# A change to a kernel

A Trainium2 kernel in raw Bass. Each change is traced through the code before it is run; then its result is given, and at the end why.

## The inputs

The reference program's inputs, by name, type and shape:

~~~text
x: float32 [8, 1024, 256]
adj: int32 [8, 1024, 1024]
L0_gnn_ln1_g: float32 [256]
L0_gnn_ln1_b: float32 [256]
L0_gnn_ln2_g: float32 [256]
L0_gnn_ln2_b: float32 [256]
L0_gnn_wq: float32 [256, 256]
L0_gnn_bq: float32 [256]
L0_gnn_wk: float32 [256, 256]
L0_gnn_bk: float32 [256]
L0_gnn_wv: float32 [256, 256]
L0_gnn_bv: float32 [256]
L0_gnn_wo: float32 [256, 256]
L0_gnn_bo: float32 [256]
L0_gnn_w1: float32 [256, 1024]
L0_gnn_b1: float32 [1024]
L0_gnn_w2: float32 [1024, 256]
L0_gnn_b2: float32 [256]
L1_gnn_Wd: float32 [256, 1024]
L1_gnn_bd: float32 [256]
L1_gnn_Wri: float32 [256, 256]
L1_gnn_bri: float32 [256]
L1_gnn_Wrh: float32 [256, 256]
L1_gnn_brh: float32 [256]
L1_gnn_Wzi: float32 [256, 256]
L1_gnn_bzi: float32 [256]
L1_gnn_Wzh: float32 [256, 256]
L1_gnn_bzh: float32 [256]
L1_gnn_Wni: float32 [256, 256]
L1_gnn_bni: float32 [256]
L1_gnn_Wnh: float32 [256, 256]
L1_gnn_bnh: float32 [256]
L1_gnn_gamma: float32 [256]
L1_gnn_beta: float32 [256]
~~~

## The kernel

This version passes the check below. Parts that the changes do not touch are left out, as marked.

~~~python
from contextlib import ExitStack
import numpy as np
import concourse.bass as bass
from concourse import mybir
ALU = mybir.AluOpType
ACT = mybir.ActivationFunctionType
F32 = mybir.dt.float32
F32R = mybir.dt.float32r
I32 = mybir.dt.int32
P = 128
NEG = -1.0e30
BIG = 3.0e38
LN_EPS = 1e-5
AGG_EPS = 1e-8
HI, LO = 0, 1
class PsumPlan:
    def __init__(self):
        self.place, self.uses = {}, {}
    def add(self, key, unit):
        self.uses[unit] = self.uses.get(unit, 0) + 1
        self.place[key] = (unit, self.uses[unit])
def gated_graph_layers(nc, x, adj, adj_t, ln1_g, ln1_b, ln2_g, ln2_b, wq, bq, wk, bk, wv, bv, wo, bo, w1, b1,
                       w2, b2, wd_t, bd, wri_t, bri, wrh_t, brh, wzi_t, bzi, wzh_t, bzh, wni_t, bni, wnh_t, bnh,
                       gamma, beta, out):
    NBATCH, S, D = x.shape
    HEADS = 8
    HD = D // HEADS
    TT = S // P
    KD = D // P
    NBLK = S // 512
# ... lines 31 to 33 left out
    KA = LABELS * KD
    SLOTS = TT * HEADS
    UNITS = SLOTS // 4
    QSCALE = float(1.0 / np.sqrt(HD))
    plan = PsumPlan()
# ... lines 39 to 47 stand in the diff
        plan.add(("s", s), f"R{s % 2}")
        for i in range(2):
            plan.add(("t", s, i), f"T{i}")
    for u in range(UNITS):
# ... lines 52 to 59 stand in the diff
    for c in range(TT // 2):
        for m in range(FM):
            plan.add(("w1", c, m), f"R{m % 2}")
        for t in (2 * c, 2 * c + 1):
            plan.add(("w2", t), "VM"[t % 2])
    for blk in range(NBLK):
# ... lines 66 to 71 left out
    for c in range(TT // 2):
        for m in range(KD):
            plan.add(("wd", c, m), "VM"[m])
        for t in (2 * c, 2 * c + 1):
            plan.add(("rz", t), "V")
# ... lines 77 to 83 stand in the diff
        splits[key] = len(splits)
    ctx = ExitStack()
    with ctx:
        def sb(name, shape, dt):
            return ctx.enter_context(nc.sbuf_tensor(name, shape, dt))
        def sem(name):
            return ctx.enter_context(nc.semaphore(name))
# ... lines 91 to 94 left out
        act_t = sb("act_t", [P, 2, KD, S], F32R)
        xin = sb("xin", [P, TT, D], F32)
        x1 = sb("x1", [P, TT, D], F32)
# ... lines 98 to 101 left out
        ones = sb("ones", [P, P], F32R)
        rows = sb("rows", [P, 3 * D], F32R)
        gamma_b = sb("gamma_b", [P, D], F32)
        beta_b = sb("beta_b", [P, D], F32)
        stats = sb("stats", [P, TT, 6], F32)
# ... lines 107 to 113 stand in the diff
        winv = sb("winv", [P, TT, LABELS], F32)
        adj_i = sb("adj_i", [P, 2, S], I32)
        edge = sb("edge", [P, LABELS * D], F32)
        with ExitStack() as a:
            pt = a.enter_context(nc.sbuf_tensor("pt", [P, 2, 4, TT, P], F32))
            vtok = a.enter_context(nc.sbuf_tensor("vtok", [P, TT, D], F32))
            prob = a.enter_context(nc.sbuf_tensor("prob", [P, 2, S], F32))
            bias = a.enter_context(nc.sbuf_tensor("bias", [P, 2, S], F32))
# ... lines 122 to 128 stand in the diff
            hid_r = a.enter_context(nc.sbuf_tensor("hid_r", [P, TT, 2, D + 2], F32R))
            out_t = a.enter_context(nc.sbuf_tensor("out_t", [P, 2, KD, 256], F32R))
            tn = a.enter_context(nc.sbuf_tensor("tn", [P, 2, D], F32))
            cand = a.enter_context(nc.sbuf_tensor("cand", [P, 2, D], F32))
        attn_end = ctx.enter_context(nc.sbuf_tensor("phase_area", [P, 2 * 4 * TT * P + 3 * 2048 + 512], F32))
# ... lines 134 to 136 left out
        def room(key):
            return unit_at[plan.place[key][0]]
        o = 0
        w_at = {}
# ... lines 141 to 148 left out
        kstack = shared_late[0:3 * HD, 0:HEADS * S].rearrange("p (h s) -> p h s", h=HEADS)
# ... lines 150 to 154 left out
        col = {}
        for i, (name, k) in enumerate((("bq", KD), ("bk", KD), ("g1", KD), ("b1n", KD), ("g2", KD), ("b2n", KD),
                                       ("b1", FM), ("bd", KD))):
            at = sum(k_ for _, k_ in (("bq", KD), ("bk", KD), ("g1", KD), ("b1n", KD), ("g2", KD), ("b2n", KD),
# ... lines 159 to 161 left out
        row_o, row_2 = rows[32:34, 0:D], rows[32:34, D:2 * D]
        row_ni, row_nh = rows[64:66, 0:D], rows[64:66, D:2 * D]
        late_d = nc.dram_tensor("late_weights", [P, 2, LATE], F32).ap()
        qk_d = nc.dram_tensor("qk_parts_d", [2, 2, D, S], F32).ap()
        full = {u: sem(f"full_{u}") for u in unit_at}
# ... lines 167 to 179 stand in the diff
        pool_step = sem("pool_step")
        bias_ready = sem("bias_ready")
        scored = sem("scored")
        ot_hi = sem("ot_hi")
        hid_parts = sem("hid_parts")
        ht_hi = sem("ht_hi")
        mask_ready = sem("mask_ready")
        w_ready = sem("w_ready")
        agg_hi = sem("agg_hi")
        tanh_done = sem("tanh_done")
# ... lines 190 to 197 stand in the diff
        w_split = sem("w_split")
        w_aux = sem("w_aux")
        rows_in = sem("rows_in")
        late_out = sem("late_out")
        w_ident = sem("w_ident")
        def full_of(eng, key):
            unit, n = plan.place[key]
            eng.wait_ge(full[unit], n)
        def free_of(eng, key):
            unit, n = plan.place[key]
            eng.wait_ge(free[unit], n)
        def unit_clear(eng, key):
            unit, n = plan.place[key]
            if n > 1:
                eng.wait_ge(free[unit], n - 1)
        def full_sem(key):
            return full[plan.place[key][0]]
        def free_sem(key):
            return free[plan.place[key][0]]
        raw = pt[:, :, :, :, :].rearrange("p a b c d -> p (a b c d)")
        with nc.Block() as block:
            @block.sync
            def _(sp):
# ... lines 221 to 242 left out
                for pair in ((wri_t, wzi_t), (wrh_t, wzh_t), (wni_t,), (wnh_t,)):
                    n = len(pair) * D
                    dst = raw[:, o:o + KD * n].rearrange("p (k n) -> p k n", k=KD)
# ... lines 246 to 249 left out
                parts = act_t[0:1, :, :, :].rearrange("p h k s -> p h (k s)").bitcast(F32)
# ... lines 251 to 255 left out
                sp.dma_start(late_d, late.bitcast(F32)).then_inc(late_out, 16)
                sp.wait_ge(rows_in, 16 * 6)
                sp.wait_ge(late_out, 16)
            @block.vector
            def _(dve):
                dve.wait_ge(w_in, 16 * 6)
                dve.tensor_copy(weights[:, HI, :], raw[:, 0:WP]).then_inc(w_split, 1)
                dve.wait_ge(w_split, 1)
                dve.tensor_tensor(weights[:, LO, :], raw[:, 0:WP], weights[:, HI, :].bitcast(F32), ALU.subtract).then_inc(w_split, 1)
# ... lines 265 to 267 left out
                parts = act_t[0:1, :, :, :].rearrange("p h k s -> p h (k s)")
                dve.tensor_scalar(col["bq"], col["bq"], QSCALE, None, ALU.mult).then_inc(w_aux, 1)
                dve.wait_ge(w_aux, 16 * 19 + 1)
                dve.tensor_tensor(x1row[:, 0:2 * D], x1row[:, 0:2 * D], xrow[:, 0:2 * D], ALU.add).then_inc(w_aux, 1)
                dve.wait_ge(w_aux, 16 * 19 + 2)
                dve.tensor_copy(parts[:, HI, 0:7 * D], x1row[:, 0:7 * D]).then_inc(dve_step, 1)
                dve.wait_ge(dve_step, 1)
                dve.tensor_tensor(parts[:, LO, 0:7 * D], x1row[:, 0:7 * D], parts[:, HI, 0:7 * D].bitcast(F32),
                                  ALU.subtract).then_inc(w_aux, 1)
                dve.wait_ge(w_in2, 16 * 7)
                dve.tensor_copy(late[:, HI, :], raw[:, 0:LATE]).then_inc(w_split, 1)
                dve.wait_ge(w_split, 3)
                dve.tensor_tensor(late[:, LO, :], raw[:, 0:LATE], late[:, HI, :].bitcast(F32), ALU.subtract).then_inc(w_split, 1)
# ... lines 281 to 287 stand in the diff
                                   pattern=[[-1, P]], channel_multiplier=1).then_inc(w_ident, 1)
        with nc.Fori(0, NBATCH) as b:
            nc.all_engine_barrier()
            for s_ in batch_sems:
                nc.sync.sem_clear(s_)
            nc.all_engine_barrier()
            with nc.Block() as block:
                x_b = x[b].rearrange("(t p) d -> p t d", p=P)
                adj_b = adj[b].rearrange("(t p) k -> t p k", p=P)
                adjt_b = adj_t[b].rearrange("(n p) (t m) -> t p n m", p=P, m=P)
                out_b = out[b].rearrange("(t p) d -> t p d", p=P)
# ... lines 299 to 317 stand in the diff
                                         ).then_inc(qs_in[t % 2], 16)
                    load_queries(0)
                    load_queries(1)
                    for t in range(2, TT):
                        sp.wait_ge(bias_ready, t - 1)
                        sp.dma_start(adj_i[:, t % 2, :], adj_b[t]).then_inc(adj_in[t % 2], 16)
                        full_of(sp, ("s", HEADS * (t - 1) - 1))
                        load_queries(t)
                    for t in range(2):
                        sp.wait_ge(bias_ready, TT - 1 + t)
                        sp.dma_start(adj_i[:, t, :].rearrange("p (n m) -> p n m", m=P), adjt_b[t]).then_inc(adj_in[t], 16)
                    full_of(sp, ("s", SLOTS - 1))
                    for part in (HI, LO):
                        sp.dma_start(late[:, part, :].bitcast(F32), late_d[:, part, :]).then_inc(late_in, 16)
                    for t in range(2, TT):
                        sp.wait_ge(mask_ready, LABELS * (t - 1))
                        sp.dma_start(adj_i[:, t % 2, :].rearrange("p (n m) -> p n m", m=P), adjt_b[t]).then_inc(adj_in[t % 2], 16)
                    for t in range(TT):
                        sp.wait_ge(y_ready, t + 1)
                        sp.dma_start(out_b[t], x1[:, t, :]).then_inc(y_out, 16)
                    sp.wait_ge(y_out, 16 * TT)
                @block.gpsimd
                def _(pool):
                    steps = [0]
                    def link(ins):
# ... lines 343 to 348 stand in the diff
                            pool.wait_ge(scored, HEADS * (t - 1))
                        if t >= 1:
                            pool.wait_ge(bias_ready, t)
                        pool.tensor_scalar(bias[:, t % 2, :], adj_i[:, t % 2, :], 0.0, NEG, ALU.is_le, ALU.mult)
                        link(pool.tensor_scalar(edge[:, :], adj_i[:, t % 2, :], 1.0, None, ALU.mult))
# ... lines 354 to 361 stand in the diff
                        pool.tensor_tensor(hid_r[:, t, LO, 0:D], x1[:, t, :], hid_r[:, t, HI, 0:D].bitcast(F32),
                                           ALU.subtract).then_inc(hid_parts, 1)
                    def blend(t):
                        pool.wait_ge(tanh_done, t + 1)
# ... lines 366 to 371 stand in the diff
                    pool.wait_ge(pool_step, steps[0])
                    link(pool.memset(hid_r[:, :, HI, D:D + 1].bitcast(F32), 1.0))
                    for t in range(TT):
# ... lines 375 to 403 stand in the diff
                    for s in range(SLOTS + 8):
                        if s < SLOTS:
                            act.wait_ge(scored, s + 1)
                            if s >= 2:
                                full_of(act, ("t", s - 2, 1))
                            act.activation(prob[:, s % 2, :], room(("s", s)), ACT.Exp, bias=negmax[:, s:s + 1], scale=-1.0,
                                           accum_out=rowsum[:, s:s + 1]).then_inc(free_sem(("s", s)), 1)
                        if 1 <= s <= SLOTS:
                            u, h = divmod(s - 1, 4)
                            full_of(act, ("t", s - 1, 1))
                            if u >= 2:
# ... lines 415 to 430 stand in the diff
                    for c in range(TT // 2):
                        for m in range(FM):
                            to_tmp(("w1", c, m), ACT.Gelu, 256, bias=col["b1"][:, m:m + 1])
                    for blk in range(NBLK):
                        for k in range(KD):
# ... lines 436 to 438 left out
                    def scale_agg(t, i):
# ... lines 440 to 442 left out
                        for e in range(2):
                            d = 2 * i + e
                            ins = act.activation(agg_s[:, d * D:(d + 1) * D], room(("agg", t, i))[:, 512 * e:512 * e + D],
                                                 ACT.Copy, scale=winv[:, t, d:d + 1])
                        ins.then_inc(free_sem(("agg", t, i)), 1)
                    def agg_high(t):
                        c = t // 2
                        for i in range(2):
# ... lines 451 to 453 left out
                            act.activation(wide[:, HI, 4 * i:4 * i + 4, (t % 2) * P:(t % 2 + 1) * P],
                                           room(("at", t, i)).rearrange("p (k m) -> p k m", m=P), ACT.Copy).then_inc(agg_hi, 1)
# ... lines 456 to 458 left out
                    def gru(t):
                        full_of(act, ("rz", t))
                        if t >= 2:
                            act.wait_ge(gru_out, t - 1)
                        act.activation(gates[:, t % 2, :], room(("rz", t)), ACT.Sigmoid).then_inc(free_sem(("rz", t)), 1)
# ... lines 464 to 471 left out
                            dense(t // 2 - 1)
                        if t >= 3 and t % 2 == 1:
                            gru(t - 3)
                            gru(t - 2)
                    agg_high(TT - 1)
# ... lines 477 to 483 stand in the diff
                    def link(ins):
# ... lines 485 to 499 stand in the diff
                    def split(key, n, hi, lo):
                        j = splits[key]
                        free_of(dve, key)
# ... lines 503 to 510 stand in the diff
                            normalise(z[:, i, :], xin, 4 * blk + i, z_ready)
# ... lines 512 to 520 stand in the diff
                        dve.wait_ge(bias_ready, t + 1)
                        dve.tensor_tensor_reduce(room(("s", s)), room(("s", s)), bias[:, t % 2, :], -1.0, BIG, ALU.add,
                                                 ALU.min, negmax[:, s:s + 1]).then_inc(scored, 1)
                    def out_low(u):
                        dve.wait_ge(ot_hi, u + 1)
                        dve.tensor_tensor(act_t[:, LO, u % 2, (u // 2) * P:(u // 2 + 1) * P], room(("ot", u))[:, 0:P],
                                          act_t[:, HI, u % 2, (u // 2) * P:(u // 2 + 1) * P].bitcast(F32),
                                          ALU.subtract).then_inc(free_sem(("ot", u)), 1)
                    score(0)
                    score(1)
                    for s in range(SLOTS + 8):
                        if s + 2 < SLOTS:
                            score(s + 2)
                        if s < SLOTS:
                            u, h = divmod(s, 4)
                            full_of(dve, ("t", s, 0))
                            if u >= 2:
# ... lines 538 to 562 stand in the diff
                            split(("z2", blk, k), 512, n2_t[:, HI, k, blk * 512:(blk + 1) * 512],
                                  n2_t[:, LO, k, blk * 512:(blk + 1) * 512])
                    for c in range(TT // 2):
                        for m in range(FM):
                            split(("w1", c, m), 256, wide[:, HI, m, :], wide[:, LO, m, :])
                        for t in (2 * c, 2 * c + 1):
                            full_of(dve, ("w2", t))
                            dve.tensor_tensor(x1[:, t, :], room(("w2", t))[:, 0:D], x1[:, t, :], ALU.add).then_inc(free_sem(("w2", t)), 1)
                    def masks(t, labels=range(4)):
                        dve.wait_ge(adj_in[t % 2], 16 * (TT // 2 + t // 2 + 1))
# ... lines 573 to 580 left out
                    for blk in range(NBLK):
                        for k in range(KD):
                            dve.wait_ge(ht_hi, blk * KD + k + 1)
                            dve.tensor_tensor(act_t[:, LO, k, blk * 512:(blk + 1) * 512], room(("ht", blk, k)),
                                              act_t[:, HI, k, blk * 512:(blk + 1) * 512].bitcast(F32),
                                              ALU.subtract).then_inc(free_sem(("ht", blk, k)), 1)
                    def weight(t, i):
# ... lines 588 to 591 left out
                        dve.reciprocal(w, w).then_inc(w_ready, 1)
                    def agg_low(t):
                        for i in range(2):
                            dve.wait_ge(agg_hi, 2 * t + i + 1)
                            dve.tensor_tensor(wide[:, LO, 4 * i:4 * i + 4, (t % 2) * P:(t % 2 + 1) * P],
                                              room(("at", t, i)).rearrange("p (k m) -> p k m", m=P),
                                              wide[:, HI, 4 * i:4 * i + 4, (t % 2) * P:(t % 2 + 1) * P].bitcast(F32),
                                              ALU.subtract).then_inc(free_sem(("at", t, i)), 1)
                    def dense(c):
                        for m in range(KD):
                            split(("wd", c, m), 256, out_t[:, HI, m, :], out_t[:, LO, m, :])
                    def gru(t):
                        free_of(dve, ("rz", t))
                        full_of(dve, ("n", t))
                        if t >= 2:
# ... lines 607 to 612 stand in the diff
                            agg_low(t - 1)
                        if t + 1 < TT:
                            masks(t + 1, (0, 1))
                        weight(t, 1)
                        if t + 1 < TT:
                            masks(t + 1, (2, 3))
                        if t >= 2 and t % 2 == 0:
                            dense(t // 2 - 1)
# ... lines 621 to 634 stand in the diff
                        pe.matmul(dst, lhs[HI], rhs[HI], start=first, stop=False)
                        pe.matmul(dst, lhs[HI], rhs[LO], start=False, stop=False)
                        return pe.matmul(dst, lhs[LO], rhs[HI], start=False, stop=last)
                    def parts(ap, *at):
                        return [ap[(slice(None), part) + at] for part in (HI, LO)]
                    def turn_rows(name, src, blk, ready):
                        for k in range(KD):
                            unit_clear(pe, (name, blk, k))
                        for i in range(4):
                            ready(i)
                            for k in range(KD):
                                ins = pe.transpose(room((name, blk, k))[:, i * P:(i + 1) * P], src(i)[:, k * P:(k + 1) * P], ident[:, :])
                                if i == 3:
# ... lines 648 to 663 stand in the diff
                        pe.matmul(room(key)[:, 0:D], ones[0:2, :], row_v, start=True, stop=False)
                        for k in range(KD):
                            ins = mm3(room(key)[:, 0:D], parts(act_t, k, slice(t * P, (t + 1) * P)), parts(w_at["v"], k), False,
                                      k == KD - 1)
                        ins.then_inc(full_sem(key), 1)
                    def scores(s):
# ... lines 670 to 676 stand in the diff
                            ins = pe.matmul(room(("s", s))[:, i * 512:(i + 1) * 512], qstack[:, t % 2, h, :],
                                            kstack[:, h, i * 512:(i + 1) * 512], start=True, stop=True)
                        ins.then_inc(full_sem(("s", s)), 1)
                    def turn_probs(s):
                        free_of(pe, ("s", s))
                        for i in range(2):
                            unit_clear(pe, ("t", s, i))
                            for k in range(4):
# ... lines 685 to 704 stand in the diff
                        pe.transpose(room(("otok", u))[:, 0:P], ots[:, u % 2, :], ident[:, :]).then_inc(full_sem(("otok", u)), 1)
                    def turn_back(u):
# ... lines 707 to 734 stand in the diff
                        for m in range(FM):
                            key = ("w1", c, m)
                            unit_clear(pe, key)
                            for k in range(KD):
                                pe.wait_ge(split_done, splits["z2", c // 2, k] + 1)
                                ins = mm3(room(key)[:, 0:256], parts(w_at["1"], k, slice(m * P, (m + 1) * P)),
                                          parts(n2_t, k, slice(c * 256, (c + 1) * 256)), k == 0, k == KD - 1)
                            ins.then_inc(full_sem(key), 1)
                        for t in (2 * c, 2 * c + 1):
# ... lines 744 to 746 left out
                            for m in range(FM):
                                pe.wait_ge(split_done, splits["w1", c, m] + 1)
                                ins = mm3(room(key)[:, 0:D], parts(wide, m, slice((t % 2) * P, (t % 2 + 1) * P)),
                                          parts(w_at["2"], m), False, m == FM - 1)
                            ins.then_inc(full_sem(key), 1)
                    for blk in range(NBLK):
                        turn_rows("ht", lambda i: x1[:, 4 * blk + i, :], blk, lambda i: free_of(pe, ("w2", 4 * blk + i)))
                    def aggregate(t, i):
                        key = ("agg", t, i)
                        unit_clear(pe, key)
                        pe.wait_ge(hid_parts, TT)
                        for e in range(2):
                            d = 2 * i + e
                            pe.wait_ge(mask_ready, LABELS * t + d + 1)
                            for k in range(TT):
                                pe.matmul(room(key)[:, 512 * e:512 * e + D + 2], mask[:, d, k, :], hid_r[:, k, HI, :],
                                          start=(k == 0), stop=False)
                                ins = pe.matmul(room(key)[:, 512 * e:512 * e + D + 2], mask[:, d, k, :], hid_r[:, k, LO, :],
                                                start=False, stop=(k == TT - 1))
                        ins.then_inc(full_sem(key), 1)
                    def turn_agg(t):
                        for i in range(2):
                            unit_clear(pe, ("at", t, i))
                            free_of(pe, ("agg", t, i))
                            for k in range(4):
                                ins = pe.transpose(room(("at", t, i))[:, k * P:(k + 1) * P],
                                                   agg_s[:, (4 * i + k) * P:(4 * i + k + 1) * P], ident[:, :])
                            ins.then_inc(full_sem(("at", t, i)), 1)
                    def dense(c):
                        for m in range(KD):
# ... lines 777 to 781 left out
                            for k in range(KA):
                                ins = mm3(room(key)[:, 0:256], parts(w_at["d"], k, slice(m * P, (m + 1) * P)),
                                          parts(wide, k), k == 0, k == KA - 1)
                            ins.then_inc(full_sem(key), 1)
                    def gru(t):
# ... lines 787 to 793 left out
                        dst = room(("rz", t))
                        pe.matmul(dst, ones[0:2, :], row_rz, start=True, stop=False)
                        for k in range(KD):
                            mm3(dst, parts(out_t, k, half), parts(w_at["rzi"], k), False, False)
                            ins = mm3(dst, parts(act_t, k, tok), parts(w_at["rzh"], k), False, k == KD - 1)
                        ins.then_inc(full_sem(("rz", t)), 1)
                        unit_clear(pe, ("n", t))
                        for at, row, src, w in ((0, row_ni, out_t, "ni"), (D, row_nh, act_t, "nh")):
                            dst = room(("n", t))[:, at:at + D]
                            pe.matmul(dst, ones[64:66, :], row, start=True, stop=False)
                            for k in range(KD):
                                ins = mm3(dst, parts(src, k, half if src is out_t else tok), parts(w_at[w], k), False, k == KD - 1)
# ... lines 806 to 848 left out
~~~

## The check

Each version is built for the chip and then run in the instruction-level simulator with its race detector on. The run must end, and the outputs must be finite and agree with the reference within bounds. A version can fail by a data race, a semaphore race, a deadlock, NaN or inf, wrong values, a read of memory that it has not written, or a refusal by the build. The simulator fills memory that was never written with NaN and refuses most reads of bytes that still belong to an earlier tile.

## Change 1, to the kernel above

~~~diff
--- before.py
+++ after.py
@@ -39,9 +39,10 @@
     for blk in range(NBLK):
         for k in range(KD):
             plan.add(("z1", blk, k), f"T{k}")
-    for blk in range(NBLK):
-        for m in range(2 * KD):
-            plan.add(("qk", blk, m), f"R{m % 2}")
+    for which in "kq":
+        for blk in range(NBLK):
+            for m in range(KD):
+                plan.add((which, blk, m), f"R{m % 2}")
     for t in range(TT):
         plan.add(("v", t), "VM"[t % 2])
     for s in range(SLOTS):
@@ -52,8 +53,8 @@
         plan.add(("pv", u), "V")
         plan.add(("otok", u), "M")
         plan.add(("ot", u), "M")
-    for t in range(TT):
-        plan.add(("wo", t), f"R{t % 2}")
+        if u % 2:
+            plan.add(("wo", u // 2), "M")
     for blk in range(NBLK):
         for k in range(KD):
             plan.add(("z2", blk, k), f"T{k}")
@@ -77,7 +78,7 @@
             plan.add(("n", t), "M")
     splits = {}
     for key in ([("z1", b_, k) for b_ in range(NBLK) for k in range(KD)]
-                + [("qk", b_, m) for b_ in range(NBLK) for m in range(2 * KD)]
+                + [(w_, b_, m) for w_ in "kq" for b_ in range(NBLK) for m in range(KD)]
                 + [("z2", b_, k) for b_ in range(NBLK) for k in range(KD)]
                 + [("w1", c, m) for c in range(TT // 2) for m in range(FM)]
                 + [("wd", c, m) for c in range(TT // 2) for m in range(KD)]):
@@ -107,7 +108,7 @@
         mv = sb("mv", [P, TT, 2], F32)
         sd = sb("sd", [P, TT], F32)
         rstd = sb("rstd", [P, TT], F32)
-        epsc = sb("epsc", [P, 1], F32)
+        minus_half = sb("minus_half", [P, TT], F32)
         negmax = sb("negmax", [P, SLOTS], F32)
         rowsum = sb("rowsum", [P, SLOTS], F32)
         rinv = sb("rinv", [P, SLOTS], F32)
@@ -122,7 +123,7 @@
             ots = a.enter_context(nc.sbuf_tensor("ots", [P, 2, P], F32))
             otok = a.enter_context(nc.sbuf_tensor("otok", [P, 2, 4, HD], F32))
         with ExitStack() as a:
-            qk_parts = a.enter_context(nc.sbuf_tensor("qk_parts", [P, NBLK, 2 * KD, 2, 512], F32R))
+            qk_parts = a.enter_context(nc.sbuf_tensor("qk_parts", [P, 2, NBLK, KD, 2, 512], F32R))
         with ExitStack() as a:
             n2_mask = a.enter_context(nc.sbuf_tensor("n2_mask", [P, 4 * S], F32R))
             wide = a.enter_context(nc.sbuf_tensor("wide", [P, 2, 8, 256], F32R))
@@ -167,13 +168,13 @@
         free = {u: sem(f"free_{u}") for u in unit_at}
         x_in = sem("x_in")
         adj_in = [sem(f"adj_in{i}") for i in range(2)]
-        qk_stored = sem("qk_stored")
+        stored = {w_: [sem(f"{w_}_stored{i}") for i in range(NBLK)] for w_ in "kq"}
         ks_in = sem("ks_in")
         qs_in = [sem(f"qs_in{i}") for i in range(2)]
         late_in = sem("late_in")
         y_out = sem("y_out")
         ln_mv = sem("ln_mv")
-        ln_sd = sem("ln_sd")
+        ln_rstd = sem("ln_rstd")
         z_ready = sem("z_ready")
         split_done = sem("split_done")
         dve_step = sem("dve_step")
@@ -190,8 +191,8 @@
         gru_out = sem("gru_out")
         z3_ready = sem("z3_ready")
         y_ready = sem("y_ready")
-        batch_sems = [*full.values(), *free.values(), x_in, *adj_in, qk_stored, ks_in, *qs_in, late_in, y_out,
-                      ln_mv, ln_sd, z_ready, split_done, dve_step, pool_step, bias_ready, scored, ot_hi, hid_parts,
+        batch_sems = [*full.values(), *free.values(), x_in, *adj_in, *stored["k"], *stored["q"], ks_in, *qs_in, late_in, y_out,
+                      ln_mv, ln_rstd, z_ready, split_done, dve_step, pool_step, bias_ready, scored, ot_hi, hid_parts,
                       ht_hi, mask_ready, w_ready, agg_hi, tanh_done, gru_out, z3_ready, y_ready]
         w_in = sem("w_in")
         w_in2 = sem("w_in2")
@@ -281,7 +282,7 @@
             @block.gpsimd
             def _(pool):
                 pool.memset(ones[:, :].bitcast(F32), 1.0)
-                pool.memset(epsc[:, :], LN_EPS)
+                pool.memset(minus_half[:, :], -0.5)
                 pool.memset(ident[:, :], 0.0).then_inc(w_ident, 1)
                 pool.wait_ge(w_ident, 1)
                 pool.affine_select(out=ident[:, :], in_=ident[:, :], compare_op=ALU.not_equal, fill=1.0, base=0,
@@ -299,19 +300,26 @@
                 @block.sync
                 def _(sp):
                     sp.dma_start(xin[:, :, :], x_b).then_inc(x_in, 16)
+                    def store_parts(i, which, blk):
+                        for m in range(KD):
+                            sp.wait_ge(split_done, splits[which, blk, m] + 1)
+                            dst = qk_d[i, :, m * P:(m + 1) * P, blk * 512:(blk + 1) * 512]
+                            sp.dma_start(dst.rearrange("h p s -> p h s"),
+                                         qk_parts[:, i, blk, m, :, :].bitcast(F32)).then_inc(stored[which][blk], 16)
+                    for blk in range(NBLK):
+                        store_parts(1, "k", blk)
+                    for blk in range(NBLK):
+                        sp.wait_ge(stored["k"][blk], 16 * KD)
+                        at = slice(blk * 512, (blk + 1) * 512)
+                        for r, part in enumerate((HI, LO, HI)):
+                            sp.dma_start(kstack[r * HD:(r + 1) * HD, :, at].bitcast(F32),
+                                         qk_d[1, part, :, at].rearrange("(h d) s -> d h s", d=HD)).then_inc(ks_in, 16)
+                    for blk in range(NBLK):
+                        store_parts(0, "q", blk)
                     for i in range(2):
                         sp.dma_start(adj_i[:, i, :], adj_b[i]).then_inc(adj_in[i], 16)
-                    for blk in range(NBLK):
-                        for m in range(2 * KD):
-                            sp.wait_ge(split_done, splits["qk", blk, m] + 1)
-                            dst = qk_d[m // KD, :, (m % KD) * P:(m % KD + 1) * P, blk * 512:(blk + 1) * 512]
-                            sp.dma_start(dst.rearrange("h p s -> p h s"),
-                                         qk_parts[:, blk, m, :, :].bitcast(F32)).then_inc(qk_stored, 16)
-                    sp.wait_ge(qk_stored, 16 * NBLK * 2 * KD)
-                    for r, part in enumerate((HI, LO, HI)):
-                        sp.dma_start(kstack[r * HD:(r + 1) * HD, :, :].bitcast(F32),
-                                     qk_d[1, part].rearrange("(h d) s -> d h s", d=HD)).then_inc(ks_in, 16)
                     def load_queries(t):
+                        sp.wait_ge(stored["q"][t * P // 512], 16 * KD)
                         for r, part in enumerate((HI, HI, LO)):
                             sp.dma_start(qstack[r * HD:(r + 1) * HD, t % 2, :, :].bitcast(F32),
                                          qk_d[0, part, :, t * P:(t + 1) * P].rearrange("(h d) s -> d h s", d=HD)
@@ -343,6 +351,12 @@
                         steps[0] += 1
                         ins.then_inc(pool_step, 1)
                         pool.wait_ge(pool_step, steps[0])
+                    norms = [0]
+                    def inverse_deviation(t0, n):
+                        norms[0] += 1
+                        pool.wait_ge(ln_mv, norms[0])
+                        link(pool.tensor_scalar(sd[:, t0:t0 + n], mv[:, t0:t0 + n, 1], LN_EPS, None, ALU.add))
+                        pool.tensor_tensor(rstd[:, t0:t0 + n], sd[:, t0:t0 + n], minus_half[:, 0:n], ALU.pow).then_inc(ln_rstd, 1)
                     def edge_bias(t):
                         pool.wait_ge(adj_in[t % 2], 16 * (t // 2 + 1))
                         if t >= 2:
@@ -354,8 +368,12 @@
                         link(pool.tensor_tensor(edge[:, :], edge[:, :], edge[:, :], ALU.mult))
                         link(pool.tensor_scalar(edge[:, :], edge[:, :], 0.1, None, ALU.mult))
                         pool.tensor_tensor(bias[:, t % 2, :], bias[:, t % 2, :], edge[:, :], ALU.add).then_inc(bias_ready, 1)
+                    for blk in range(NBLK):
+                        inverse_deviation(4 * blk, 4)
                     for t in range(TT):
                         edge_bias(t)
+                    for blk in range(NBLK):
+                        inverse_deviation(4 * blk, 4)
                     def hid_rows(t):
                         free_of(pool, ("w2", t))
                         link(pool.tensor_copy(hid_r[:, t, HI, 0:D], x1[:, t, :]))
@@ -366,6 +384,10 @@
                         link(pool.tensor_tensor(tn[:, t % 2, :], x1[:, t, :], cand[:, t % 2, :], ALU.subtract))
                         link(pool.tensor_tensor(tn[:, t % 2, :], tn[:, t % 2, :], gates[:, t % 2, D:2 * D], ALU.mult))
                         pool.tensor_tensor(x1[:, t, :], cand[:, t % 2, :], tn[:, t % 2, :], ALU.add).then_inc(gru_out, 1)
+                    def affine(t):
+                        pool.wait_ge(z3_ready, t + 1)
+                        link(pool.tensor_tensor(x1[:, t, :], x1[:, t, :], gamma_b[:, :], ALU.mult))
+                        pool.tensor_tensor(x1[:, t, :], x1[:, t, :], beta_b[:, :], ALU.add).then_inc(y_ready, 1)
                     full_of(pool, ("w1", 0, FM - 1))
                     pool.memset(hid_r[:, :, :, D:D + 2].bitcast(F32), 0.0).then_inc(pool_step, 1)
                     steps[0] += 1
@@ -375,29 +397,26 @@
                         hid_rows(t)
                     for t in range(TT):
                         blend(t)
-                    for t in range(TT):
-                        pool.wait_ge(z3_ready, t + 1)
-                        link(pool.tensor_tensor(x1[:, t, :], x1[:, t, :], gamma_b[:, :], ALU.mult))
-                        pool.tensor_tensor(x1[:, t, :], x1[:, t, :], beta_b[:, :], ALU.add).then_inc(y_ready, 1)
+                        if t % 2 == 0:
+                            continue
+                        inverse_deviation(t - 1, 2)
+                        affine(t - 1)
+                        affine(t)
                 @block.scalar
                 def _(act):
-                    def deviation(n):
-                        act.wait_ge(ln_mv, n)
-                        act.activation(sd[:, :], mv[:, :, 1], ACT.Sqrt, bias=epsc[:, 0:1]).then_inc(ln_sd, 1)
                     def to_tmp(key, func, n, **how):
                         j = splits[key]
                         if j >= 2:
                             act.wait_ge(split_done, j - 1)
                         full_of(act, key)
                         act.activation(tmp[:, j % 2, 0:n], room(key)[:, 0:n], func, **how).then_inc(free_sem(key), 1)
-                    deviation(1)
                     for blk in range(NBLK):
                         for k in range(KD):
                             to_tmp(("z1", blk, k), ACT.Identity, 512, scale=col["g1"][:, k:k + 1], bias=col["b1n"][:, k:k + 1])
-                    for blk in range(NBLK):
-                        for m in range(2 * KD):
-                            name, scale = (("bq", QSCALE), ("bk", 1.0))[m // KD]
-                            to_tmp(("qk", blk, m), ACT.Identity, 512, scale=scale, bias=col[name][:, m % KD:m % KD + 1])
+                    for which, scale in (("k", 1.0), ("q", QSCALE)):
+                        for blk in range(NBLK):
+                            for m in range(KD):
+                                to_tmp((which, blk, m), ACT.Identity, 512, scale=scale, bias=col["b" + which][:, m:m + 1])
                     for t in range(TT):
                         full_of(act, ("v", t))
                         act.activation(vtok[:, t, :], room(("v", t))[:, 0:D], ACT.Copy).then_inc(free_sem(("v", t)), 1)
@@ -415,16 +434,15 @@
                                 full_of(act, ("pv", u - 2))
                             act.activation(pt[:, u % 2, h, 4:8, :].rearrange("p k q -> p (k q)"), room(("t", s - 1, 1)),
                                            ACT.Copy).then_inc(free_sem(("t", s - 1, 1)), 1)
-                        if s % 4 == 2 and s >= 6 and (s - 6) // 4 < UNITS:
-                            u = (s - 6) // 4
+                        if s % 4 == 1 and s >= 9:
+                            u = (s - 9) // 4
                             full_of(act, ("pv", u))
                             act.activation(ots[:, u % 2, :], room(("pv", u))[:, 0:P], ACT.Copy).then_inc(free_sem(("pv", u)), 1)
-                        if s % 4 == 0 and s >= 8:
-                            u = (s - 8) // 4
+                        if s % 4 == 3 and s >= 11:
+                            u = (s - 11) // 4
                             full_of(act, ("ot", u))
                             act.activation(act_t[:, HI, u % 2, (u // 2) * P:(u // 2 + 1) * P], room(("ot", u))[:, 0:P],
                                            ACT.Copy).then_inc(ot_hi, 1)
-                    deviation(2)
                     for blk in range(NBLK):
                         for k in range(KD):
                             to_tmp(("z2", blk, k), ACT.Identity, 512, scale=col["g2"][:, k:k + 1], bias=col["b2n"][:, k:k + 1])
@@ -477,7 +495,6 @@
                     dense(TT // 2 - 1)
                     gru(TT - 2)
                     gru(TT - 1)
-                    deviation(3)
                 @block.vector
                 def _(dve):
                     steps = [0]
@@ -485,15 +502,17 @@
                         steps[0] += 1
                         ins.then_inc(dve_step, 1)
                         dve.wait_ge(dve_step, steps[0])
-                    def moments(src, n):
-                        for t in range(TT):
+                    norms = [0]
+                    def moments(src, tiles):
+                        for t in tiles:
                             ins = dve.bn_stats(stats[:, t, :], src[:, t, :])
                         link(ins)
-                        for t in range(TT):
+                        for t in tiles:
                             ins = dve.bn_aggr(mv[:, t, :], stats[:, t, :])
                         ins.then_inc(ln_mv, 1)
-                        dve.wait_ge(ln_sd, n)
-                        link(dve.reciprocal(rstd[:, :], sd[:, :]))
+                    def wait_for_deviation():
+                        norms[0] += 1
+                        dve.wait_ge(ln_rstd, norms[0])
                     def normalise(dst, src, t, signal):
                         dve.tensor_scalar(dst, src[:, t, :], mv[:, t, 0:1], rstd[:, t:t + 1], ALU.subtract,
                                           ALU.mult).then_inc(signal, 1)
@@ -503,8 +522,10 @@
                         link(dve.tensor_copy(hi, tmp[:, j % 2, 0:n]))
                         dve.tensor_tensor(lo, tmp[:, j % 2, 0:n], hi.bitcast(F32), ALU.subtract).then_inc(split_done, 1)
                     dve.wait_ge(x_in, 16)
-                    moments(xin, 1)
-                    for blk in range(NBLK):
+                    for blk in range(NBLK):
+                        moments(xin, range(4 * blk, 4 * blk + 4))
+                    for blk in range(NBLK):
+                        wait_for_deviation()
                         if blk:
                             full_of(dve, ("z1", blk - 1, KD - 1))
                         for i in range(4):
@@ -512,9 +533,14 @@
                         for k in range(KD):
                             split(("z1", blk, k), 512, act_t[:, HI, k, blk * 512:(blk + 1) * 512],
                                   act_t[:, LO, k, blk * 512:(blk + 1) * 512])
-                    for blk in range(NBLK):
-                        for m in range(2 * KD):
-                            split(("qk", blk, m), 512, qk_parts[:, blk, m, HI, :], qk_parts[:, blk, m, LO, :])
+                    for i, which in ((1, "k"), (0, "q")):
+                        for blk in range(NBLK):
+                            for m in range(KD):
+                                split((which, blk, m), 512, qk_parts[:, i, blk, m, HI, :], qk_parts[:, i, blk, m, LO, :])
+                    def residual(t):
+                        full_of(dve, ("wo", t))
+                        dve.tensor_tensor(x1[:, t, :], room(("wo", t))[:, 0:D], xin[:, t, :], ALU.add).then_inc(free_sem(("wo", t)), 1)
+                        free_of(dve, ("wo", t))
                     def score(s):
                         t = s // HEADS
                         full_of(dve, ("s", s))
@@ -538,25 +564,26 @@
                                 full_of(dve, ("pv", u - 2))
                             dve.tensor_copy(pt[:, u % 2, h, 0:4, :].rearrange("p k q -> p (k q)"),
                                             room(("t", s, 0))).then_inc(free_sem(("t", s, 0)), 1)
-                        if s % 4 == 2 and s >= 6 and (s - 6) // 4 < UNITS:
-                            u = (s - 6) // 4
+                        if s % 4 == 1 and s >= 9:
+                            u = (s - 9) // 4
                             free_of(dve, ("s", 4 * u + 3))
                             link(dve.reciprocal(rinv[:, 4 * u:4 * u + 4], rowsum[:, 4 * u:4 * u + 4]))
                             full_of(dve, ("otok", u))
                             dve.tensor_tensor(otok[:, u % 2, :, :], room(("otok", u))[:, 0:P].rearrange("p (h d) -> p h d", d=HD),
                                               rinv[:, 4 * u:4 * u + 4].rearrange("p (h a) -> p h a", a=1).broadcast_to([P, 4, HD]),
                                               ALU.mult).then_inc(free_sem(("otok", u)), 1)
-                        if s % 4 == 0 and s >= 8:
-                            out_low((s - 8) // 4)
-                    for t in range(TT):
-                        full_of(dve, ("wo", t))
-                        dve.tensor_tensor(x1[:, t, :], room(("wo", t))[:, 0:D], xin[:, t, :], ALU.add).then_inc(free_sem(("wo", t)), 1)
-                    free_of(dve, ("wo", TT - 2))
-                    free_of(dve, ("wo", TT - 1))
-                    moments(x1, 2)
+                        if s % 4 == 3 and s >= 11:
+                            out_low((s - 11) // 4)
+                        if s % 8 == 1 and s >= 17:
+                            residual((s - 17) // 8)
+                            if s == 41:
+                                moments(x1, range(4))
+                    residual(TT - 1)
+                    moments(x1, range(4, TT))
                     for blk in range(NBLK):
                         if blk:
                             full_of(dve, ("z2", blk - 1, KD - 1))
+                        wait_for_deviation()
                         for i in range(4):
                             normalise(z[:, i, :], x1, 4 * blk + i, z_ready)
                         for k in range(KD):
@@ -607,6 +634,13 @@
                             dve.wait_ge(gru_out, t - 1)
                         link(dve.tensor_tensor(tn[:, t % 2, :], room(("n", t))[:, D:2 * D], gates[:, t % 2, 0:D], ALU.mult))
                         dve.tensor_tensor(tn[:, t % 2, :], room(("n", t))[:, 0:D], tn[:, t % 2, :], ALU.add).then_inc(free_sem(("n", t)), 1)
+                    def last_norm(c):
+                        pair = (2 * c, 2 * c + 1)
+                        dve.wait_ge(gru_out, 2 * c + 2)
+                        moments(x1, pair)
+                        wait_for_deviation()
+                        for t in pair:
+                            normalise(x1[:, t, :], x1, t, z3_ready)
                     for t in range(TT):
                         weight(t, 0)
                         if t >= 1:
@@ -621,14 +655,14 @@
                         if t >= 3 and t % 2 == 1:
                             gru(t - 3)
                             gru(t - 2)
+                        if t >= 4 and t % 2 == 0:
+                            last_norm(t // 2 - 2)
                     agg_low(TT - 1)
                     dense(TT // 2 - 1)
                     gru(TT - 2)
+                    last_norm(TT // 2 - 2)
                     gru(TT - 1)
-                    dve.wait_ge(gru_out, TT)
-                    moments(x1, 3)
-                    for t in range(TT):
-                        normalise(x1[:, t, :], x1, t, z3_ready)
+                    last_norm(TT // 2 - 1)
                 @block.tensor
                 def _(pe):
                     def mm3(dst, lhs, rhs, first, last):
@@ -648,16 +682,14 @@
                                     ins.then_inc(full_sem((name, blk, k)), 1)
                     for blk in range(NBLK):
                         turn_rows("z1", lambda i: z[:, i, :], blk, lambda i: pe.wait_ge(z_ready, 4 * blk + i + 1))
-                    for blk in range(NBLK):
-                        for m in range(2 * KD):
-                            key = ("qk", blk, m)
-                            unit_clear(pe, key)
-                            w = w_at["qk"[m // KD]]
-                            for k in range(KD):
-                                pe.wait_ge(split_done, splits["z1", blk, k] + 1)
-                                ins = mm3(room(key)[:, 0:512], parts(w, k, slice((m % KD) * P, (m % KD + 1) * P)),
-                                          parts(act_t, k, slice(blk * 512, (blk + 1) * 512)), k == 0, k == KD - 1)
-                            ins.then_inc(full_sem(key), 1)
+                    for key in [(w_, blk, m) for w_ in "kq" for blk in range(NBLK) for m in range(KD)]:
+                        which, blk, m = key
+                        unit_clear(pe, key)
+                        for k in range(KD):
+                            pe.wait_ge(split_done, splits["z1", blk, k] + 1)
+                            ins = mm3(room(key)[:, 0:512], parts(w_at[which], k, slice(m * P, (m + 1) * P)),
+                                      parts(act_t, k, slice(blk * 512, (blk + 1) * 512)), k == 0, k == KD - 1)
+                        ins.then_inc(full_sem(key), 1)
                     for t in range(TT):
                         key = ("v", t)
                         unit_clear(pe, key)
@@ -670,7 +702,7 @@
                         t, h = divmod(s, HEADS)
                         unit_clear(pe, ("s", s))
                         if s == 0:
-                            pe.wait_ge(ks_in, 48)
+                            pe.wait_ge(ks_in, 48 * NBLK)
                         if h == 0:
                             pe.wait_ge(qs_in[t % 2], 48 * (t // 2 + 1))
                         for i in range(2):
@@ -685,20 +717,22 @@
                                 ins = pe.transpose(room(("t", s, i))[:, k * P:(k + 1) * P],
                                                    prob[:, s % 2, (4 * i + k) * P:(4 * i + k + 1) * P], ident[:, :])
                             ins.then_inc(full_sem(("t", s, i)), 1)
-                    def attend(u):
+                    def attend(u, quarter):
                         g = u % 2
-                        unit_clear(pe, ("pv", u))
-                        free_of(pe, ("t", 4 * u + 3, 0))
-                        free_of(pe, ("t", 4 * u + 3, 1))
-                        if u == 0:
-                            free_of(pe, ("v", TT - 2))
-                            free_of(pe, ("v", TT - 1))
-                        for k in range(TT):
+                        if quarter == 0:
+                            unit_clear(pe, ("pv", u))
+                            free_of(pe, ("t", 4 * u + 3, 0))
+                            free_of(pe, ("t", 4 * u + 3, 1))
+                            if u == 0:
+                                free_of(pe, ("v", TT - 2))
+                                free_of(pe, ("v", TT - 1))
+                        for k in range(quarter * TT // 4, (quarter + 1) * TT // 4):
                             for h in range(4):
                                 ins = pe.matmul(room(("pv", u))[h * HD:(h + 1) * HD, 0:P],
                                                 vtok[:, k, (4 * g + h) * HD:(4 * g + h + 1) * HD],
                                                 pt[:, u % 2, h, k, :], start=(k == 0), stop=(k == TT - 1))
-                        ins.then_inc(full_sem(("pv", u)), 1)
+                        if quarter == 3:
+                            ins.then_inc(full_sem(("pv", u)), 1)
                     def turn_out(u):
                         unit_clear(pe, ("otok", u))
                         free_of(pe, ("pv", u))
@@ -707,28 +741,31 @@
                         free_of(pe, ("otok", u))
                         pe.transpose(room(("ot", u))[:, 0:P], otok[:, u % 2, :, :].rearrange("p h d -> p (h d)"),
                                      ident[:, :]).then_inc(full_sem(("ot", u)), 1)
+                    def project(t):
+                        key = ("wo", t)
+                        unit_clear(pe, key)
+                        free_of(pe, ("ot", 2 * t + 1))
+                        pe.matmul(room(key)[:, 0:D], ones[32:34, :], row_o, start=True, stop=False)
+                        for k in range(KD):
+                            ins = mm3(room(key)[:, 0:D], parts(act_t, k, slice(t * P, (t + 1) * P)), parts(w_at["o"], k), False,
+                                      k == KD - 1)
+                        ins.then_inc(full_sem(key), 1)
                     scores(0)
                     scores(1)
-                    for s in range(SLOTS + 4):
+                    for s in range(SLOTS + 8):
+                        if 4 <= s < SLOTS + 4:
+                            attend(s // 4 - 1, s % 4)
                         if s + 2 < SLOTS:
                             scores(s + 2)
                         if s < SLOTS:
                             turn_probs(s)
-                        if s % 4 == 0 and s >= 4:
-                            attend(s // 4 - 1)
-                        if s % 4 == 2 and s >= 6:
-                            turn_out((s - 6) // 4)
-                        if s % 4 == 3 and s >= 7:
-                            turn_back((s - 7) // 4)
-                    for t in range(TT):
-                        key = ("wo", t)
-                        unit_clear(pe, key)
-                        free_of(pe, ("ot", 2 * t + 1))
-                        pe.matmul(room(key)[:, 0:D], ones[32:34, :], row_o, start=True, stop=False)
-                        for k in range(KD):
-                            ins = mm3(room(key)[:, 0:D], parts(act_t, k, slice(t * P, (t + 1) * P)), parts(w_at["o"], k), False,
-                                      k == KD - 1)
-                        ins.then_inc(full_sem(key), 1)
+                        if s % 4 == 1 and s >= 9:
+                            turn_out((s - 9) // 4)
+                        if s % 4 == 2 and s >= 10:
+                            turn_back((s - 10) // 4)
+                        if s % 8 == 0 and s >= 16:
+                            project((s - 16) // 8)
+                    project(TT - 1)
                     for blk in range(NBLK):
                         turn_rows("z2", lambda i: z[:, i, :], blk, lambda i: pe.wait_ge(z_ready, TT + 4 * blk + i + 1))
                     for c in range(TT // 2):
~~~

### Trace

1. The diff, hunk by hunk.
 - Plan: `qk` keys become `k` then `q` keys on R0/R1. The `wo` keys leave R and join M, after `ot` of each odd u.
 - `splits`: keys renamed in the same order.
 - SBUF: `epsc` becomes `minus_half [P, TT]`; `qk_parts` becomes `[P, 2, NBLK, KD, 2, 512]`.
 - Semaphores: `qk_stored` becomes `stored["k"/"q"][blk]`; `ln_sd` becomes `ln_rstd`; `batch_sems` follows.
 - Setup: the memset writes `minus_half`.
 - Sync: K stores, K loads, Q stores, then `adj_i`; query loads wait on `stored["q"]`.
 - Pool: `inverse_deviation` computes `rstd` with `pow`; `affine` is interleaved with `blend`.
 - Scalar: `deviation` removed; K before Q; `ots` copies move to s = 4u+9, `ot` copies to s = 4u+11.
 - Vector: `moments` per tile range, `residual` in the attention loop, `last_norm` per pair; `otok` scaling at s = 4u+9, `out_low` at s = 4u+11.
 - Tensor: K and Q keys in one loop; `ks_in` wait becomes `48 * NBLK`; `attend` in quarters at the head of each trip; `turn_out` at 4u+9, `turn_back` at 4u+10, `project` at 8t+16.

2. Sizes. `if s == 41: moments(x1, range(4))` follows `residual(3)`, since (41-17)//8 = 3. `for i in range(4)` over blocks of 512 tokens, with `s == 41` and `range(4, TT)`, fits S = 1024: TT = 8, NBLK = 2, SLOTS = 64, UNITS = 16. `kstack` takes 3·HD partitions, consistent with HD = 32, D = 256, KD = 2.

3. K and Q path. Each block has KD stores of 16 on its own semaphore, so `sp.wait_ge(stored["k"][blk], 16 * KD)` waits for all 32 and no partial count can pass. The Trainium skill says that only the full increment means all data of a DMA has landed, and here the full total is required. K loads post 2 blocks · 3 · 16 = 96, and PE waits `48 * NBLK` = 96. For t = 3, `t * P // 512` = 0; for t = 4 it is 1. Counts agree. `qk_parts` keeps the same element count. What else shares the bytes of `kstack` lies partly in lines left out.

4. Normalisation counts. Vector calls `moments` twice, so `ln_mv` reaches 1 and 2. Pool's first two `inverse_deviation` calls wait for 1 and 2 and raise `ln_rstd` to 1 and 2; Vector waits for 1 and 2. The attention pair takes both to 4, and four pairs take them to 8. Pool reaches its third call only after all `edge_bias` trips, but Vector waits for it only after attention. No cycle there. `minus_half` is written in the setup block, before the batch loop's `all_engine_barrier`. Whether GpSimd takes `pow` in `tensor_tensor` the Trainium skill does not say.

5. Unit V. `plan.add(("v", t), "VM"[t % 2])` gives V four uses (t = 0, 2, 4, 6), so `pv` 0 is use 5 and `pv` 1 is use 6. PE at s = 4..7 runs `attend(0, 0..3)`; quarter 3 raises `full[V]` to 5. At s = 8 the first statement is `attend(1, 0)`, whose `unit_clear(pe, ("pv", u))` waits for `free[V]` >= 5. Who raises it to 5, and what does that need?

6. The fifth free comes from Scalar: `if s % 4 == 1 and s >= 9`, u = 0 at s = 9. Scalar's trip 9 first runs the Exp for slot 9, which needs `scored` >= 10 and `t` (7, 1). PE issued `scores(9)` at s = 7 and `turn_probs(7)` at s = 7, so these can be met. Then `1 <= s <= SLOTS` gives u, h = divmod(8, 4) = (2, 0), and `full_of(act, ("t", s - 1, 1))` waits for slot 8's transposes. Only after that comes the `ots` copy that frees `pv` 0.

7. Slot 8's transposes are `turn_probs(8)`, issued on PE in trip s = 8, after `attend(s // 4 - 1, s % 4)` in the same trip. PE stands at `unit_clear` inside `attend(1, 0)`. So PE waits for `free[V]` = 5 from Scalar, and Scalar waits for `full[T1]` of slot 8 from PE. Could another engine free V? Only Scalar's `ots` copy carries `free_sem(("pv", u))`, and `v` frees account for just four. Could PE pass a stalled wait? The wait sits on PE's own instruction stream, ahead of the transposes; the skill's early pull on TensorE concerns LDWEIGHTS passing in-flight matmuls, not a transpose passing an unmet wait. The cycle stands. The old order had `attend(1)` after `turn_probs(8)` and freed `pv` 0 at Scalar's s = 6, so the cycle is new.

8. Unit M, for a second place. Uses: four `v`, then `otok` 0 = 5, `ot` 0 = 6, `otok` 1 = 7, `ot` 1 = 8, `wo` 0 = 9, `otok` 2 = 10. PE runs `project(0)` at s = 16, then `turn_out(2)` at s = 17, whose `unit_clear` waits for `free[M]` >= 9, the free of `wo` 0. Vector raises that in `residual(0)` at s = 17, but the `s % 4 == 1` block stands earlier in that trip with u = 2: `full_of(dve, ("otok", u))` waits for `full[M]` >= 10. PE cannot give 10 before 9 is freed. This is a second cycle, reached only if the first were absent.

9. Loop ends. With `range(SLOTS + 8)`, s reaches 71: `turn_out` u = 15 at 69, `turn_back` at 70, `out_low` at 71, `project` 0..6 at 16..64 and `project(7)` after. All units are covered, so the trip counts themselves are sound.

10. `last_norm`. `last_norm(0)` at t = 4 follows `gru(0)` and `gru(1)` at t = 3, and `last_norm(2)` follows `gru(6)`; Pool's `blend` needs only gru results already issued (`blend` 5 before `last_norm(2)`). No cycle shows there.

11. Weighing. The cycle at PE trip 8 and Scalar trip 9 depends on fixed program order and integer counts, so it holds on every schedule and in the first batch. The M cycle at trip 17 comes later. No printed race or unwritten read stands before the attention loop; the `pow` operand and hidden aliases stay the small uncertainty. The forecast is a hang.

Verdict before the run: it deadlocks (chance of passing: 2 in 100).

### Result

The version deadlocked.

~~~text
DeadlockException: Deadlock detected!
simulate(): machine quiescent with 5 timeline(s) still parked — deadlock:
  Core 0: ACT waits for PE, PE waits for ACT.
  The program has branches, so an instruction said to be still to come may never run.
  Core 0: ACT is stuck at I-759 (EventSemaphore, just before kernel.py:435): full_T1 (Sem103) is 10 and must be >= 11. PE I-2527 (Matmult, kernel.py:680) adds 1 on each pass of its loop, and PE is stuck in that loop at I-2834; 77 more instructions would add to it.
  Core 0: PE is stuck at I-2834 (EventSemaphore, just before kernel.py:731): free_V (Sem110) is 4 and must be >= 5. ACT I-699 (Activation, kernel.py:422) adds 1 on each pass of its loop, and ACT is stuck in that loop at I-759; 35 more instructions would add to it.
  Core 0: SP is stuck at I-286 (EventSemaphore, just before kernel.py:324): full_R1 (Sem101) is 9 and must be >= 12. PE I-2557 (Matmult, kernel.py:671) adds 1 on each pass of its loop, and PE is stuck in that loop at I-2834; 59 more instructions would add to it.
  Core 0: PL is stuck at I-468 (EventSemaphore, just before kernel.py:366): scored (Sem131) is 10 and must be >= 16. DVE I-6123 (ISA, kernel.py:548) adds 1 on each pass of its loop, and DVE is stuck in that loop at I-1563; 63 more instructions would add to it.
  Core 0: DVE is stuck at I-1563 (EventSemaphore, just before kernel.py:548): full_R0 (Sem100) is 9 and must be >= 10. PE I-2549 (Matmult, kernel.py:671) adds 1 on each pass of its loop, and PE is stuck in that loop at I-2834; 59 more instructions would add to it.
~~~

## Trying a fix

Steps 5 to 7 found this: PE I-2834 has `free_V` 4 and needs 5, ACT I-759 has `full_T1` 10 and needs 11. ACT must free V in trip 4u+8, before the next slot's transposes; step 8's M cycle needs `residual` ahead of the `otok` wait.

~~~diff
--- before.py
+++ after.py
@@ -435,6 +435,6 @@
                             act.activation(pt[:, u % 2, h, 4:8, :].rearrange("p k q -> p (k q)"), room(("t", s - 1, 1)),
                                            ACT.Copy).then_inc(free_sem(("t", s - 1, 1)), 1)
-                        if s % 4 == 1 and s >= 9:
-                            u = (s - 9) // 4
+                        if s % 4 == 0 and s >= 8:
+                            u = (s - 8) // 4
                             full_of(act, ("pv", u))
                             act.activation(ots[:, u % 2, :], room(("pv", u))[:, 0:P], ACT.Copy).then_inc(free_sem(("pv", u)), 1)
@@ -565,4 +565,8 @@
                             dve.tensor_copy(pt[:, u % 2, h, 0:4, :].rearrange("p k q -> p (k q)"),
                                             room(("t", s, 0))).then_inc(free_sem(("t", s, 0)), 1)
+                        if s % 8 == 1 and s >= 17:
+                            residual((s - 17) // 8)
+                            if s == 41:
+                                moments(x1, range(4))
                         if s % 4 == 1 and s >= 9:
                             u = (s - 9) // 4
@@ -575,8 +579,4 @@
                         if s % 4 == 3 and s >= 11:
                             out_low((s - 11) // 4)
-                        if s % 8 == 1 and s >= 17:
-                            residual((s - 17) // 8)
-                            if s == 41:
-                                moments(x1, range(4))
                     residual(TT - 1)
                     moments(x1, range(4, TT))
~~~

At trip 8 Scalar needs only `pv` 0 and slot 7's transposes, both issued by PE in trip 7. At trip 17 `residual(0)` needs only `project(0)` from trip 16. Copies of `ots` still cover u = 0..15, the last at 68. The remaining risk is behind the old stop: the pairwise last norms, left-out PE lines, and `pt` reusing `qk_parts` bytes while only the first Q block's stores are awaited. A pass is likely. Chance of passing: 83 in 100.

The patched version passed the check.

The pass bears out both moves together, not either alone; the patched version was not run on a chip. It cures the fault, and every stage stays in the loop. "ACT must free V in trip 4u+8" overstates: `attend` after `turn_probs` would also break the cycle. "Scalar needs only" omits `scored` >= 9, from Vector's trip 6. The `pt` reuse is not "behind the old stop": slots 2 and 3 write over the second Q block's bytes of `qk_parts`, and the first run had passed those slots.

## Why change 1 failed

The rule comes from the code: a wait holds its stream, so a unit's reuse must not wait for a free that stands, in another stream, behind a wait for work the reusing engine issues later. Before the change `attend(1)` followed `turn_probs(8)` and Scalar copied `pv` 0 at s = 6; `wo` used R0 and R1 after the loop. A chip would hang likewise (not run): the Trainium skill's page on debugging hangs lists unsatisfiable waits.

The trace in hindsight. Steps 5 to 7 decided it and hold; the message adds the count of the transposes, which they left out. Step 8's second cycle never ran by itself, but the code supports it, and the patched version removes it too. Step 2's sizes fit the message's counts. Step 3 looked for aliases of `kstack` but passed over a printed one: `pt` and `qk_parts` each open a fresh `ExitStack`, with equal word counts, so `pt` reuses bytes that the Q stores read. The first query loads follow those stores on SP's queue, and within a ring a later packet's write comes after an earlier packet's read. Nothing is ordered across engines, so this covers only the parts of a store whose ring also carries a query load that PE awaits; the pass shows no race there. Step 10's "needs only" is too narrow: from `blend(2)` on, Pool's stream also stands behind its waits on `ln_mv` and `z3_ready` for the pair before, which an earlier `last_norm` on Vector meets, so its finding of no cycle stands. The `pow` doubt of steps 4 and 11 is settled for the build and the simulator by the pass.

To carry over. When a software-pipelined loop moves a stage or its drain, or gives a stage another unit, list for each reuse of a unit the waits that stand before the freeing instruction in its stream, and check that none needs, directly or through another stream, work behind the reusing engine's wait.
